# A change to a kernel

A Trainium2 kernel in raw Bass. Each change is traced through the code before it is run; then its result is given, and at the end why.

## The inputs

From the reference program:

~~~python
kernel_name = 'mk_adj_preln_d4_adj_r2_5a9217'
~~~

The reference program's inputs, by name, type and shape:

~~~text
x: float32 [2048, 128]
adj: float32 [2048, 2048]
L0_gnn_weight: float32 [128, 128]
L0_gnn_att_weight: float32 [4, 64]
L2_gnn_W: float32 [3, 128, 128]
L3_gnn_W: float32 [128, 128]
L3_gnn_a: float32 [1, 256]
~~~

## The kernel

This version passes the check below. Parts that the changes do not touch are left out, as marked.

~~~python
import concourse.bass as bass
from concourse import mybir
from contextlib import ExitStack
F32 = mybir.dt.float32
F32R = mybir.dt.float32r
I32 = mybir.dt.int32
BF16 = mybir.dt.bfloat16
ALU = mybir.AluOpType
ACT = mybir.ActivationFunctionType
AX_X = mybir.AxisListType.X
P = 128
N = 2048
T = N // P
D = 128
H = 4
F = D // H
F1 = F + 1
HALF = N // 2
HT = T // 2
BANK = 512
# ... lines 21 to 23 left out
CHUNKS = ((0, 5), (5, 10), (10, 16))
NC = len(CHUNKS)
EPS = 1e-5
TINY = 1.2e-38
KB = 1024
LOW = 1.25
def gnn_stack(nc, x, adj, w0, att0, w2, w3, a3, out):
    ctx = ExitStack()
    with ctx:
        def at(name, kb, shape, dt=F32):
            return nc.alloc_sbuf_tensor_at(name, shape, dt, offset=int((kb + LOW) * KB))
        def sem(name):
            return ctx.enter_context(nc.semaphore(name))
        A = at("A", 0, [P, T, N], BF16)
        ATr = at("ATr", 0, [P, T, HALF], F32R)
        AT = at("AT", 64, [P, T, N], BF16)
        X = at("X", 128, [P, T, D])
        WX = at("WX", 136, [P, T, WC])
        WH = WX[:, :, 0:H * F1].rearrange("p t (h f) -> p t h f", f=F1)
        B = 144.5
# ... lines 44 to 54 left out
        ub = [at(f"ub_{b}", B + 29 + 4 * b, [P, HALF]) for b in range(2)]
        vb = [at(f"vb_{b}", B + 37 + 4 * b, [P, HALF]) for b in range(2)]
# ... lines 57 to 65 stand in the diff
        ATc = [at(f"ATc_{b}", B + 39 + 0.75 * b, [P, NC, P], BF16) for b in range(2)]
        mB = [at(f"mB_{b}", [B + 42, B + 52][b], [P, H * P]) for b in range(2)]
# ... lines 68 to 74 stand in the diff
        acc = at("acc", B + 15, [P, T, PC])
# ... lines 76 to 80 left out
        den_hi = [at(f"den_hi_{b}", 136 + 8 * b, [P, T, P], F32R) for b in range(2)]
        den_lo = [at(f"den_lo_{b}", 152 + 8 * b, [P, T, P], F32R) for b in range(2)]
# ... lines 83 to 85 left out
        zb = [at(f"zb_{b}", 168 + 4 * b, [P, HT, P]) for b in range(2)]
        dv = [at(f"dv_{b}", 176 + 2 * b, [P, BANK]) for b in range(2)]
        diag3 = [at(f"diag3_{b}", 168 + 2 * b, [P, BANK]) for b in range(2)]
        cB3 = at("cB3", 180, [P, N])
        rB3 = at("rB3", 188, [P, N])
        dT = [at(f"dT_{b}", 196 + 2 * b, [P, BANK]) for b in range(2)]
        mx = [at(f"mx_{b}", 200 + 2 * b, [P, BANK]) for b in range(2)]
        XW = at("XW", 204, [P, T, D])
        uT = at("uT", 136, [P, N])
        Un = at("Un", 144, [P, T, D])
# ... lines 96 to 101 stand in the diff
            for n in shape[1:]:
                size *= n
            size = -(-size * (2 if dt == BF16 else 4) // 32) * 32
            t = nc.alloc_sbuf_tensor_at(name, shape, dt, offset=int(top[0]))
            top[0] += size
            return t
        ident = const("ident", [P, P])
        identb = const("identb", [P, P], BF16)
# ... lines 110 to 115 stand in the diff
        a3B = const("a3B", [P, 2, D])
# ... lines 117 to 122 left out
        pcol = const("pcol", [P, T, H])
        ccol = const("ccol", [P, T, H])
        cmax = const("cmax", [P, T, H])
# ... lines 126 to 134 stand in the diff
        wsum = const("wsum", [P, H, F1])
        xwc = [const(f"xwc_{b}", [P, D]) for b in range(2)]
        c3 = const("c3", [P, T])
        c3s = const("c3s", [P, T])
        r3 = const("r3", [P, T])
        inv = const("inv", [P, T])
        deg = const("deg", [P, T])
        bank = [ctx.enter_context(nc.psum_tensor(f"bank{i}", [P, BANK], F32)) for i in range(8)]
# ... lines 143 to 160 left out
        logits_ready = sem("logits_ready")
# ... lines 162 to 171 left out
        over_ready = sem("over_ready")
        over_bank = sem("over_bank")
        choice = sem("choice")
# ... lines 175 to 184 left out
        zc_exp = sem("zc_exp")
# ... lines 186 to 191 stand in the diff
        uv_free = sem("uv_free")
# ... lines 193 to 200 left out
        atr_ready = sem("atr_ready")
        half_done = sem("half_done")
        xw_cur = sem("xw_cur")
        z_ready = sem("z_ready")
        den_ready = sem("den_ready")
        lo_ready = sem("lo_ready")
        num_bank = sem("num_bank")
        num_free = sem("num_free")
        dT_ready = sem("dT_ready")
        rec_ready = sem("rec_ready")
        att_ready = sem("att_ready")
        att_free = sem("att_free")
        u_bank = sem("u_bank")
        uT_ready = sem("uT_ready")
        u_turned = sem("u_turned")
        un_ready = sem("un_ready")
        pmax = sem("pmax")
        rec_seq = sem("rec_seq")
        act_seq = sem("act_seq")
        leaky_ready = sem("leaky_ready")
        dmax = sem("dmax")
        x_final = sem("x_final")
        passed = sem("passed")
# ... lines 224 to 240 stand in the diff
                lead(it + 1, it + 1)
# ... lines 242 to 249 left out
        def steps(engine, lead, follow, turn=None):
            lead(0, 0, 0)
            for half in range(2):
                s0 = T * half
                with engine.Fori(0, HT - 1) as g:
                    for b in range(2):
                        lead(s0 + 2 * g + b + 1, 2 * g + b + 1, (b + 1) % 2)
                        follow(s0 + 2 * g + b, 2 * g + b, b, half)
                lead(s0 + T - 1, T - 1, 1)
                follow(s0 + T - 2, T - 2, 0, half)
                if half == 0:
                    if turn is not None:
                        turn()
                    lead(T, 0, 0)
                follow(s0 + T - 1, T - 1, 1, half)
# ... lines 265 to 280 left out
        def _(pool):
# ... lines 282 to 312 left out
            for q in range(4):
                ts = slice(4 * q, 4 * q + 4)
                for k, (dst, x0, x1) in enumerate((
# ... lines 316 to 323 left out
                    step.then_inc(pieces0_ready, 1)
# ... lines 325 to 331 stand in the diff
                        h = 2 * g + e
                        pool.wait_ge(oT_ready, 4 * g + 2 * e + 2)
                        nc.gpsimd.tensor_copy(whc[e][:, :, :], WH[:, :, bass.ds(h, 1), :].rearrange("p t o f -> p t (o f)")).then_inc(cur_ready, 1)
                        nc.gpsimd.tensor_copy(cc[e][:, :], c1col[:, bass.ds(h, 1), :].rearrange("p o t -> p (o t)")).then_inc(cur_ready, 1)
                        nc.gpsimd.tensor_copy(cc2[e][:, :], c2col[:, bass.ds(h, 1), :].rearrange("p o t -> p (o t)")).then_inc(cur_ready, 1)
# ... lines 337 to 343 left out
            def row_diagonals(it, b):
                for k, col in enumerate((pcol, mcol)):
# ... lines 346 to 348 left out
                    nc.gpsimd.tensor_tensor(rows[b % 2][:, k, :, :],
                                            ident[:, :].unsqueeze(1).to_broadcast([P, H, P]),
                                            col[:, bass.ds(it, 1), :].rearrange("p o h -> p (o h)").unsqueeze(2)
                                            .to_broadcast([P, H, P]), ALU.mult).then_inc(rows_ready, 1)
# ... lines 353 to 355 left out
            def less_m(it, b):
# ... lines 357 to 359 left out
                nc.gpsimd.tensor_tensor(z, z, mB[b % 2][:, :].unsqueeze(1).to_broadcast([P, NC, H * P]),
                                        ALU.subtract).then_inc(zc_less, 1)
            def by_slots():
# ... lines 363 to 369 stand in the diff
            pool.wait_ge(logits_ready, 2)
            n0 = 48
            for k in range(8):
# ... lines 373 to 405 stand in the diff
            act.dma_start(attB[:, :, :].rearrange("p h f -> p (h f)"),
# ... lines 407 to 411 left out
            def turn_h(dst, use):
                for q in range(4):
                    act.wait_ge(hT_banks, 4 * use + q + 1)
                    nc.scalar.copy(dst[:, q * BANK:(q + 1) * BANK], bank[q][:, :]).then_inc(hT_ready, 1)
# ... lines 416 to 444 left out
            def slot_logits(it, b):
# ... lines 446 to 452 left out
                for c in range(NC):
                    for h in range(H):
                        last = nc.scalar.activation(zc[b][:, c, h, :], bank[4 + 2 * (b % 2)][:, P * h:P * h + P], ACT.Identity,
                                                    bias=wc[b][:, c, H * F1 + h:H * F1 + h + 1])
# ... lines 457 to 463 left out
            def slot_exp(it, b):
                act.wait_ge(zc_less, it + 3)
                z = zc[b][:, :, :, :].rearrange("p c h i -> p (c h i)")
                nc.scalar.activation(z, z, ACT.Exp).then_inc(zc_exp, 1)
                if not isinstance(it, int) or it > 0:
                    copy_output(it - 1)
            def by_slots():
# ... lines 471 to 477 stand in the diff
                        act.wait_ge(mm_bank, base + 2 * g + b + 1)
# ... lines 479 to 482 left out
            for t in range(T):
                act.wait_ge(proj_banks, 4 + t + 1)
                nc.scalar.copy(ys[:, t, :], bank[4 + t % 4][:, 0:3 * D]).then_inc(proj_ready, 1)
# ... lines 486 to 488 left out
            for q in range(4):
                act.wait_ge(proj_banks, 4 + T + q + 1)
                nc.scalar.copy(XW[:, 4 * q:4 * q + 4, :].rearrange("p t f -> p (t f)"), bank[4 + q][:, :]).then_inc(proj_ready, 1)
            for k in range(8):
# ... lines 493 to 523 stand in the diff
            def turn_h(src, layer, use):
                pe.wait_ge(h_ready, layer + 1)
# ... lines 526 to 646 left out
            def by_slots():
                pe.wait_ge(pieces0_ready, 17)
                broadcast_rows(0, 0)
# ... lines 650 to 656 stand in the diff
                with pe.Fori(0, HT) as g:
# ... lines 658 to 683 left out
            pe.wait_ge(proj_ready, 8 + T)
# ... lines 685 to 724 stand in the diff
            done = [0]
            def then(instruction):
                done[0] += 1
                instruction.then_inc(vec, 1)
                dve.wait_ge(vec, done[0])
# ... lines 730 to 747 left out
            def split(src, dst, rest):
                then(nc.vector.tensor_copy(dst[:, :, 0:D], src))
                then(nc.vector.tensor_tensor(rest[:, :, :], src, dst[:, :, 0:D], ALU.subtract))
                then(nc.vector.tensor_copy(dst[:, :, D:2 * D], rest[:, :, :]))
                nc.vector.tensor_tensor(dst[:, :, 2 * D:3 * D], rest[:, :, :], dst[:, :, D:2 * D],
                                        ALU.subtract).then_inc(pieces_ready, 1)
# ... lines 754 to 760 left out
            nc.vector.tensor_tensor(W2[:, 0, :], W2[:, 0, :], W2[:, 2, :], ALU.subtract).then_inc(w2_ready, 1)
# ... lines 762 to 767 left out
            for k, col in enumerate((pcol, ccol)):
                then(nc.vector.tensor_tensor(pr, WH[:, :, :, 0:F],
                                             attB[:, :, F * k:F * k + F].unsqueeze(1).to_broadcast([P, T, H, F]), ALU.mult))
# ... lines 771 to 777 stand in the diff
                dve.wait_ge(bc_copied, 4 * h + 4)
# ... lines 779 to 781 left out
            for it in range(T):
# ... lines 783 to 788 left out
                nc.vector.tensor_scalar(some[:, it, :], bank[6 + it % 2][:, 0:T], 0.0, None,
                                        ALU.is_gt).then_inc(some_ready, 1)
# ... lines 791 to 795 left out
            then(nc.vector.tensor_tensor(cmax[:, :, :], cmax[:, :, :],
                                         cmin[:, :].unsqueeze(1).to_broadcast([P, T, H]), ALU.add))
# ... lines 798 to 808 stand in the diff
            dve.wait_ge(rank_bank, 2)
# ... lines 810 to 816 stand in the diff
            nc.vector.tensor_scalar(dense[:, :], bank[5][:, 0:1], 0.0, None, ALU.is_gt).then_inc(choice, 1)
# ... lines 818 to 823 stand in the diff
                then(nc.vector.reciprocal(tcol[:, :, :].unsqueeze(3), o[:, :, :, F:F1]))
                then(nc.vector.tensor_tensor(o[:, :, :, 0:F], o[:, :, :, 0:F],
                                             tcol[:, :, :].unsqueeze(3).to_broadcast([P, T, H, F]), ALU.mult))
# ... lines 827 to 832 stand in the diff
                        for half in range(2):
# ... lines 834 to 874 left out
            def by_slots():
# ... lines 876 to 880 left out
            def counted(part):
                def run():
# ... lines 883 to 889 stand in the diff
            dve.wait_ge(mm_copied, T + 2)
# ... lines 891 to 901 left out
            def narrow(half, tiles):
                for kt in tiles:
                    nc.vector.tensor_copy(ATr[:, kt, :], AT[:, kt, HALF * half:HALF * half + HALF]).then_inc(atr_ready, 1)
# ... lines 905 to 917 left out
            for k, col in enumerate((c3, r3)):
                then(nc.vector.tensor_tensor(pr3[:, :, :], XW[:, :, :],
                                             a3B[:, k:k + 1, :].to_broadcast([P, T, D]), ALU.mult))
# ... lines 921 to 949 stand in the diff
            join(acc3, s3[1])
            nc.vector.tensor_tensor(X[:, :, :], X[:, :, :], s3[1][:, :, :], ALU.add).then_inc(x_final, 1)
# ... lines 952 to 967 left out
~~~

## The check

Each version is built for the chip and then run in the instruction-level simulator with its race detector on. The run must end, and the outputs must be finite and agree with the reference within bounds. A version can fail by a data race, a semaphore race, a deadlock, NaN or inf, wrong values, a read of memory that it has not written, or a refusal by the build. The simulator fills memory that was never written with NaN and refuses most reads of bytes that still belong to an earlier tile.

## Change 1, to the kernel above

~~~diff
--- before.py
+++ after.py
@@ -57,9 +57,9 @@
         pb = [at(f"pb_{b}", B + 45 + 4 * b, [P, HALF]) for b in range(2)]
         diag = [at(f"diag_{b}", B + 53 + 2 * b, [P, BANK]) for b in range(2)]
         O = at("O", B + 57, [P, T, H, F1])
+        pmcol, p2col, c2col = (at(name, B + 65.5 + 0.25 * k, [P, H, T]) for k, name in enumerate(("pmcol", "p2col", "c2col")))
         Oc = at("Oc", 136, [P, T, H, F1])
         slots = at("slots", B + 16, [P, T, T])
-        slotb = at("slotb", B + 40.5, [P, T, T], BF16)
         G = [at(f"G_{b}", B + 4 * b, [P, T, P], BF16) for b in range(2)]
         zc = [at(f"zc_{b}", B + 8 + 6 * b, [P, NC, H, P]) for b in range(4)]
         wc = [at(f"wc_{b}", B + 32 + 1.75 * b, [P, NC, WC]) for b in range(4)]
@@ -68,7 +68,6 @@
         rows = [at(f"rows_{b}", B + 44 + 4 * b, [P, 2, H, P]) for b in range(2)]
         rest0 = at("rest0", B + 52, [P, 4, WC])
         tri = at("tri", B + 54.25, [P, P], BF16)
-        iota = at("iota", B + 54.5, [P, P], BF16)
         some = at("some", B + 54.75, [P, T, T], BF16)
         whp = at("whp", B + 55.25, [P, T, 3, WC], BF16)
         Os = at("Os", B + 29, [P, T, H, F1])
@@ -96,6 +95,14 @@
         acc3 = at("acc3", 152, [P, T, PC])
         pcs3 = at("pcs3", 176.5, [P, T, PW], BF16)
         s3 = [at("s3_0", 189, [P, T, D]), at("s3_1", 197, [P, T, D])]
+        denc = [at(f"denc_{b}", 24 * b, [P, NC, N]) for b in range(2)]
+        dTc = [at(f"dTc_{b}", 48 + 8 * b, [P, T, P]) for b in range(2)]
+        G3 = [at(f"G3_{b}", 136 + 4 * b, [P, T, P], BF16) for b in range(2)]
+        yc = [[at(f"yc_{b}{c}", 152 + 8 * b + 2 * c, [P, BANK]) for c in range(4)] for b in range(2)]
+        E01 = at("E01", 168, [P, N])
+        Eb = at("Eb", 176, [P, T, P], BF16)
+        ATc3 = [at(f"ATc3_{b}", 196 + 1.5 * b, [P, NC, P]) for b in range(2)]
+        tc = [at(f"tc_{b}", 199 + 2 * b, [P, BANK]) for b in range(2)]
         top = [(LOW + 212.5) * KB]
         def const(name, shape, dt=F32):
             size = 1
@@ -110,6 +117,14 @@
         ones = const("ones", [P, P])
         zeros = const("zeros", [P, P], BF16)
         onesb = const("onesb", [P, P], BF16)
+        slotb = const("slotb", [P, T, T], BF16)
+        iota = const("iota", [P, P], BF16)
+        rp = const("rp", [P, T, 3], BF16)
+        rc = [const(f"rc_{b}", [P, NC]) for b in range(2)]
+        er = [const(f"er_{b}", [P, NC]) for b in range(2)]
+        mk = const("mk", [P, T])
+        over3 = const("over3", [P, 1])
+        dense3 = const("dense3", [P, 1], I32)
         over = const("over", [P, 1])
         dense = const("dense", [P, 1], I32)
         W3 = const("W3", [P, D])
@@ -126,9 +141,6 @@
         mcol = const("mcol", [P, T, H])
         tcol = const("tcol", [P, T, H])
         cmin = const("cmin", [P, H])
-        pmcol = const("pmcol", [P, H, T])
-        p2col = const("p2col", [P, H, T])
-        c2col = const("c2col", [P, H, T])
         c1col = const("c1col", [P, H, T])
         cc = [const(f"cc_{e}", [P, T]) for e in range(2)]
         cc2 = [const(f"cc2_{e}", [P, T]) for e in range(2)]
@@ -186,6 +198,26 @@
         pc_ready = sem("pc_ready")
         pc_used = sem("pc_used")
         oc_copied = sem("oc_copied")
+        e01_ready = sem("e01_ready")
+        rp_ready = sem("rp_ready")
+        g3_ready = sem("g3_ready")
+        g3_used = sem("g3_used")
+        rc_seq = sem("rc_seq")
+        e3_copied = sem("e3_copied")
+        er_ready = sem("er_ready")
+        u3_ready = sem("u3_ready")
+        denc_ready = sem("denc_ready")
+        num3_bank = sem("num3_bank")
+        ln_ready = sem("ln_ready")
+        y_ready = sem("y_ready")
+        t_ready = sem("t_ready")
+        s_ready = sem("s_ready")
+        z3_ready = sem("z3_ready")
+        z3_leaky = sem("z3_leaky")
+        dT3_ready = sem("dT3_ready")
+        att3_ready = sem("att3_ready")
+        att3_used = sem("att3_used")
+        un3_kept = sem("un3_kept")
         guard_ready = sem("guard_ready")
         cur_ready = sem("cur_ready")
         uv_ready = sem("uv_ready")
@@ -224,17 +256,29 @@
         stored = sem("stored")
         CREDIT = {uv_free: 2, p_free: 2, oT_ready: 4, o_turned: 2, o_kept: 2, at_copied: 4, mm_copied: 2,
                   some_ready: 2, gathered: 2, w_copied: 2, e_copied: 2, rows_bank: 4, zc_less: 2, pc_ready: 4,
+                  g3_used: 2, e3_copied: 2, num3_bank: 8, t_ready: 4, att3_ready: 8, att3_used: 8, un3_kept: 2,
                   pc_used: 4, zc_ready: 2, num_bank: 4, num_free: 4, att_ready: 2, att_free: 2}
         def apart(engine):
             engine.sem_inc(passed, 1)
-        def choose(engine, by_slots, over_all):
-            engine.wait_ge(choice, 2)
-            flag = engine.alloc_register("dense_" + str(engine.engine).split(".")[-1])
-            engine.reg_load(flag, dense[0:1, 0:1])
+        def choose(engine, layer, by_slots, over_all):
+            first = layer == 0
+            engine.wait_ge(choice, 2 if first else 3)
+            flag = engine.alloc_register(f"dense_{layer}_" + str(engine.engine).split(".")[-1])
+            engine.reg_load(flag, (dense if first else dense3)[0:1, 0:1])
             with engine.If_ne(flag, 0):
                 over_all()
             with engine.Else():
                 by_slots()
+        def sweep(engine, tile_step):
+            for it in range(2):
+                tile_step(it, it)
+            with engine.Fori(1, HT - 1) as g:
+                for b in range(2):
+                    tile_step(2 * g + b, b)
+            for it in range(T - 2, T):
+                tile_step(it, it % 2)
+        def within(it, ahead):
+            return not isinstance(it, int) or 0 <= it + ahead < T
         def rounds(engine, lead, follow):
             lead(0, 0)
             for it in range(2):
@@ -325,7 +369,7 @@
                     count += 1
                     pool.wait_ge(pieces0_ready, count)
             def over_all():
-                pool.wait_ge(guard_ready, 1)
+                pool.wait_ge(guard_ready, 5)
                 pool.wait_ge(bc_copied, 16)
                 with pool.Fori(0, 2) as g:
                     for e in range(2):
@@ -363,7 +407,7 @@
                 row_diagonals(0, 0)
                 rounds(pool, next_diagonals, less_m)
                 pool.sem_inc(diag_ready, 32)
-            choose(pool, by_slots, over_all)
+            choose(pool, 0, by_slots, over_all)
             rstd_of(1)
             rstd_of(2)
             rstd_of(3)
@@ -373,33 +417,57 @@
                 diagonal(diag3[k % 2], (c3, r3)[k // 4][:, 4 * (k % 4):4 * (k % 4) + 4], n0 + k)
             pool.wait_ge(bc_bank, n0 + 8)
             pool.wait_ge(bc_copied, n0 + 8)
-            def z_step(jt, s=None):
-                for q in range(2):
-                    if s is not None:
-                        pool.wait_ge(lo_ready, 2 * s + q + 1)
-                        if not isinstance(s, int):
-                            apart(pool)
-                    nc.gpsimd.tensor_tensor(zb[q][:, :, :],
-                                            cB3[:, bass.ds(jt * P, P)].unsqueeze(1).to_broadcast([P, HT, P]),
-                                            r3[:, HT * q:HT * q + HT].unsqueeze(2).to_broadcast([P, HT, P]),
-                                            ALU.add).then_inc(z_ready, 1)
-            def lo_step(s, jt, b):
-                for q in range(2):
-                    pool.wait_ge(den_ready, 2 * s + q + 1)
-                    qs = slice(HT * q, HT * q + HT)
-                    nc.gpsimd.tensor_tensor(den_lo[b][:, qs, :], zb[q][:, :, :], den_hi[b][:, qs, :].bitcast(F32),
-                                            ALU.subtract).then_inc(lo_ready, 1)
-                if isinstance(jt, int) and jt == T - 1:
-                    if s == T - 1:
-                        z_step(0, s)
-                else:
-                    z_step(jt + 1, s)
-            def att_step(s, jt, b, half):
-                for c in range(2):
-                    pool.wait_ge(rec_ready, 2 * s + c + 1)
-                    nc.gpsimd.tensor_tensor(mx[c][:, :], dT[c][:, :], mx[c][:, :], ALU.mult).then_inc(att_ready, 1)
-            z_step(0)
-            steps(pool, lo_step, att_step)
+            def over_all3():
+                def z_step(jt, s=None):
+                    for q in range(2):
+                        if s is not None:
+                            pool.wait_ge(lo_ready, 2 * s + q + 1)
+                            if not isinstance(s, int):
+                                apart(pool)
+                        nc.gpsimd.tensor_tensor(zb[q][:, :, :],
+                                                cB3[:, bass.ds(jt * P, P)].unsqueeze(1).to_broadcast([P, HT, P]),
+                                                r3[:, HT * q:HT * q + HT].unsqueeze(2).to_broadcast([P, HT, P]),
+                                                ALU.add).then_inc(z_ready, 1)
+                def lo_step(s, jt, b):
+                    for q in range(2):
+                        pool.wait_ge(den_ready, 2 * s + q + 1)
+                        qs = slice(HT * q, HT * q + HT)
+                        nc.gpsimd.tensor_tensor(den_lo[b][:, qs, :], zb[q][:, :, :], den_hi[b][:, qs, :].bitcast(F32),
+                                                ALU.subtract).then_inc(lo_ready, 1)
+                    if isinstance(jt, int) and jt == T - 1:
+                        if s == T - 1:
+                            z_step(0, s)
+                    else:
+                        z_step(jt + 1, s)
+                def att_step(s, jt, b, half):
+                    for c in range(2):
+                        pool.wait_ge(rec_ready, 2 * s + c + 1)
+                        nc.gpsimd.tensor_tensor(mx[c][:, :], dT[c][:, :], mx[c][:, :], ALU.mult).then_inc(att_ready, 1)
+                z_step(0)
+                steps(pool, lo_step, att_step)
+            def z3(it, b):
+                pool.wait_ge(att3_ready, 4 * it + 4)
+                if not isinstance(it, int):
+                    apart(pool)
+                nc.gpsimd.tensor_tensor(dTc[b][:, :, :], rB3[:, bass.ds(it * P, P)].unsqueeze(1).to_broadcast([P, T, P]),
+                                        c3[:, :].unsqueeze(2).to_broadcast([P, T, P]), ALU.add).then_inc(z3_ready, 1)
+            def att3(it, b, c):
+                pool.wait_ge(dT3_ready, it + 1)
+                pool.wait_ge(s_ready, 4 * it + c + 1)
+                nc.gpsimd.tensor_tensor(yc[b][c][:, :], yc[b][c][:, :],
+                                        dTc[b][:, 4 * c:4 * c + 4, :].rearrange("p j i -> p (j i)"),
+                                        ALU.mult).then_inc(att3_ready, 1)
+            def tile3(it, b):
+                if within(it, 1):
+                    z3(it + 1, 1 - b)
+                att3(it, b, 0)
+                att3(it, b, 1)
+                att3(it, b, 2)
+                att3(it, b, 3)
+            def by_slots3():
+                z3(0, 0)
+                sweep(pool, tile3)
+            choose(pool, 3, by_slots3, over_all3)
         @block.scalar
         def _(act):
             act.dma_start(W0[:, :], w0).then_inc(w_loaded, 16)
@@ -471,7 +539,7 @@
                 rounds(act, slot_logits, slot_exp)
                 copy_output(T - 1)
                 act.sem_inc(bc_copied, 32)
-            choose(act, by_slots, over_all)
+            choose(act, 0, by_slots, over_all)
             def products(dst, base):
                 with act.Fori(0, HT) as g:
                     for b in range(2):
@@ -493,31 +561,69 @@
                 act.wait_ge(bc_bank, 48 + k + 1)
                 nc.scalar.copy((cB3, rB3)[k // 4][:, (k % 4) * BANK:(k % 4 + 1) * BANK], bank[4 + k % 2][:, :]).then_inc(bc_copied, 1)
             act.wait_ge(bc_copied, 56)
-            def den_step(s, jt, b):
-                act.wait_ge(num_bank, 2 * s + 2)
-                for q in range(2):
-                    z = zb[q][:, :, :]
-                    act.wait_ge(leaky_ready, 2 * s + q + 1)
-                    nc.scalar.activation(z, z, ACT.Exp).then_inc(act_seq, 1)
-                    act.wait_ge(act_seq, 2 * s + q + 1)
-                    nc.scalar.copy(den_hi[b][:, HT * q:HT * q + HT, :], z).then_inc(den_ready, 1)
-            def dT_step(s, jt, b, half):
-                for c in range(2):
-                    act.wait_ge(att_ready, 2 * s + c + 1)
-                    apart(act)
-                    lo = HALF * half + BANK * c
-                    nc.scalar.activation(dT[c][:, :], rB3[:, lo:lo + BANK], ACT.Exp, bias=c3[:, bass.ds(jt, 1)])
-                    nc.scalar.activation(dv[c][:, :], rB3[:, lo:lo + BANK], ACT.Exp, bias=c3s[:, bass.ds(jt, 1)],
-                                         scale=0.01).then_inc(dT_ready, 1)
-                act.wait_ge(att_free, s + 1)
-                nc.scalar.copy(xwc[b][:, :], XW[:, bass.ds(jt, 1), :].rearrange("p o f -> p (o f)")).then_inc(xw_cur, 1)
-            steps(act, den_step, dT_step)
-            for q in range(4):
-                act.wait_ge(u_bank, q + 1)
-                nc.scalar.copy(uT[:, q * BANK:(q + 1) * BANK], bank[4 + q][:, :]).then_inc(uT_ready, 1)
-            for q in range(4):
-                act.wait_ge(u_turned, q + 1)
-                nc.scalar.copy(Un[:, 4 * q:4 * q + 4, :].rearrange("p t f -> p (t f)"), bank[q][:, :]).then_inc(un_ready, 1)
+            def over_all3():
+                def den_step(s, jt, b):
+                    act.wait_ge(num_bank, 2 * s + 2)
+                    for q in range(2):
+                        z = zb[q][:, :, :]
+                        act.wait_ge(leaky_ready, 2 * s + q + 1)
+                        nc.scalar.activation(z, z, ACT.Exp).then_inc(act_seq, 1)
+                        act.wait_ge(act_seq, 2 * s + q + 1)
+                        nc.scalar.copy(den_hi[b][:, HT * q:HT * q + HT, :], z).then_inc(den_ready, 1)
+                def dT_step(s, jt, b, half):
+                    for c in range(2):
+                        act.wait_ge(att_ready, 2 * s + c + 1)
+                        apart(act)
+                        lo = HALF * half + BANK * c
+                        nc.scalar.activation(dT[c][:, :], rB3[:, lo:lo + BANK], ACT.Exp, bias=c3[:, bass.ds(jt, 1)])
+                        nc.scalar.activation(dv[c][:, :], rB3[:, lo:lo + BANK], ACT.Exp, bias=c3s[:, bass.ds(jt, 1)],
+                                             scale=0.01).then_inc(dT_ready, 1)
+                    act.wait_ge(att_free, s + 1)
+                    nc.scalar.copy(xwc[b][:, :], XW[:, bass.ds(jt, 1), :].rearrange("p o f -> p (o f)")).then_inc(xw_cur, 1)
+                steps(act, den_step, dT_step)
+                for q in range(4):
+                    act.wait_ge(u_bank, q + 1)
+                    nc.scalar.copy(uT[:, q * BANK:(q + 1) * BANK], bank[4 + q][:, :]).then_inc(uT_ready, 1)
+                for q in range(4):
+                    act.wait_ge(u_turned, q + 1)
+                    nc.scalar.copy(Un[:, 4 * q:4 * q + 4, :].rearrange("p t f -> p (t f)"), bank[q][:, :]).then_inc(un_ready, 1)
+            def exp_er(it, b):
+                act.wait_ge(e3_copied, it + 3)
+                if within(it, -2):
+                    act.wait_ge(denc_ready, 3 * it - 3)
+                nc.scalar.activation(er[b][:, :], rc[b][:, :], ACT.Exp, scale=0.01).then_inc(er_ready, 1)
+            def exp_u(it, b, c):
+                act.wait_ge(e3_copied, it + 3)
+                act.wait_ge(num3_bank, 4 * it + 4)
+                nc.scalar.activation(denc[b][:, c, :], cB3[:, :], ACT.Exp, bias=rc[b][:, c:c + 1]).then_inc(u3_ready, 1)
+            def exp_ln(it, b, c):
+                n = 4 * it + c
+                act.wait_ge(num3_bank, n + 9)
+                act.wait_ge(att3_used, n + 1)
+                nc.scalar.activation(yc[b][c][:, :], bank[c][:, :], ACT.Ln).then_inc(ln_ready, 1)
+                act.wait_ge(ln_ready, n + 1)
+                nc.scalar.activation(yc[b][c][:, :], yc[b][c][:, :], ACT.Exp, scale=-1.0).then_inc(y_ready, 1)
+            def exp_dT(it, b):
+                act.wait_ge(z3_leaky, it + 1)
+                z = dTc[b][:, :, :].rearrange("p j i -> p (j i)")
+                nc.scalar.activation(z, z, ACT.Exp).then_inc(dT3_ready, 1)
+            def tile3(it, b):
+                if within(it, 1):
+                    exp_er(it + 1, 1 - b)
+                for c in range(4):
+                    if within(it, 1) and c < NC:
+                        exp_u(it + 1, 1 - b, c)
+                    exp_ln(it, b, c)
+                if within(it, 1):
+                    exp_dT(it + 1, 1 - b)
+            def by_slots3():
+                nc.scalar.activation(E01[:, :], cB3[:, :], ACT.Exp, scale=0.01).then_inc(e01_ready, 1)
+                exp_er(0, 0)
+                for c in range(NC):
+                    exp_u(0, 0, c)
+                exp_dT(0, 0)
+                sweep(act, tile3)
+            choose(act, 3, by_slots3, over_all3)
             products(acc3, 3 * T)
         @block.tensor
         def _(pe):
@@ -650,7 +756,7 @@
                 gather(0, 0)
                 rounds(pe, prepare, slot_output)
                 pe.sem_inc(bc_bank, 32)
-            choose(pe, by_slots, over_all)
+            choose(pe, 0, by_slots, over_all)
             def product(adjacency, pieces, number):
                 pe.wait_ge(pieces_ready, number + 1)
                 base = T * number
@@ -685,40 +791,89 @@
             for k in range(8):
                 broadcast(diag3, 48 + k, k % 2)
             pe.wait_ge(bc_copied, 56)
-            for c in range(4):
-                last = nc.tensor.matmul(bank[4 + c][:, :], zeros[:, :], zeros[:, 0:1].to_broadcast([P, BANK]),
-                                        start=True, stop=False)
-            def num_step(s, jt, b):
-                pe.wait_ge(lo_ready, 2 * s + 2)
-                pe.wait_ge(num_free, 2 * s + 2)
-                for kt in range(T):
-                    if isinstance(s, int) and s % T == 0:
-                        pe.wait_ge(atr_ready, s + kt + 1)
-                    for part, den in enumerate((den_hi, den_lo)):
-                        for c in range(2):
-                            last = nc.tensor.matmul(bank[2 * b + c][:, :], den[b][:, kt, :],
-                                                    ATr[:, kt, BANK * c:BANK * c + BANK],
-                                                    start=kt == 0 and part == 0, stop=kt == T - 1 and part == 1)
-                            if kt == T - 1 and part == 1:
-                                last.then_inc(num_bank, 1)
-            def u_step(s, jt, b, half):
-                pe.wait_ge(xw_cur, s + 1)
-                for c in range(2):
-                    pe.wait_ge(att_ready, 2 * s + c + 3)
-                    last = nc.tensor.matmul(bank[4 + 2 * half + c][:, :], xwc[b][:, :], mx[c][:, :], start=False,
-                                            stop=False)
-                last.then_inc(att_free, 1)
-            steps(pe, num_step, u_step)
-            for c in range(4):
-                nc.tensor.matmul(bank[4 + c][:, :], zeros[:, :], zeros[:, 0:1].to_broadcast([P, BANK]),
-                                 start=False, stop=True).then_inc(u_bank, 1)
-            pe.wait_ge(num_free, 4 * T + 4)
-            for t in range(T):
-                pe.wait_ge(uT_ready, t // 4 + 1)
-                last = nc.tensor.transpose(bank[t // 4][:, P * (t % 4):P * (t % 4) + P], uT[:, P * t:P * t + P],
-                                           ident[:, :])
-                if t % 4 == 3:
-                    last.then_inc(u_turned, 1)
+            pe.wait_ge(over_ready, 2)
+            nc.tensor.matmul(bank[7][:, 0:1], ones[:, :], over3[:, :], start=True, stop=True).then_inc(over_bank, 1)
+            def over_all3():
+                for c in range(4):
+                    last = nc.tensor.matmul(bank[4 + c][:, :], zeros[:, :], zeros[:, 0:1].to_broadcast([P, BANK]),
+                                            start=True, stop=False)
+                def num_step(s, jt, b):
+                    pe.wait_ge(lo_ready, 2 * s + 2)
+                    pe.wait_ge(num_free, 2 * s + 2)
+                    for kt in range(T):
+                        if isinstance(s, int) and s % T == 0:
+                            pe.wait_ge(atr_ready, s + kt + 1)
+                        for part, den in enumerate((den_hi, den_lo)):
+                            for c in range(2):
+                                last = nc.tensor.matmul(bank[2 * b + c][:, :], den[b][:, kt, :],
+                                                        ATr[:, kt, BANK * c:BANK * c + BANK],
+                                                        start=kt == 0 and part == 0, stop=kt == T - 1 and part == 1)
+                                if kt == T - 1 and part == 1:
+                                    last.then_inc(num_bank, 1)
+                def u_step(s, jt, b, half):
+                    pe.wait_ge(xw_cur, s + 1)
+                    for c in range(2):
+                        pe.wait_ge(att_ready, 2 * s + c + 3)
+                        last = nc.tensor.matmul(bank[4 + 2 * half + c][:, :], xwc[b][:, :], mx[c][:, :], start=False,
+                                                stop=False)
+                    last.then_inc(att_free, 1)
+                steps(pe, num_step, u_step)
+                for c in range(4):
+                    nc.tensor.matmul(bank[4 + c][:, :], zeros[:, :], zeros[:, 0:1].to_broadcast([P, BANK]),
+                                     start=False, stop=True).then_inc(u_bank, 1)
+                pe.wait_ge(num_free, 4 * T + 4)
+                for t in range(T):
+                    pe.wait_ge(uT_ready, t // 4 + 1)
+                    last = nc.tensor.transpose(bank[t // 4][:, P * (t % 4):P * (t % 4) + P], uT[:, P * t:P * t + P],
+                                               ident[:, :])
+                    if t % 4 == 3:
+                        last.then_inc(u_turned, 1)
+            def gather3(it, b):
+                pe.wait_ge(g3_ready, it + 1)
+                pe.wait_ge(e3_copied, it + 1)
+                for c, (first, end) in enumerate(CHUNKS):
+                    for jt in range(first, end):
+                        nc.tensor.matmul(bank[4 + b][:, P * c:P * c + P], G3[b][:, jt, :],
+                                         AT[:, jt, bass.ds(it * P, P)], start=jt == first, stop=jt == end - 1 and c > 0)
+                    if c == 0:
+                        nc.tensor.matmul(bank[4 + b][:, 0:P], Eb[:, bass.ds(it, 1), :].rearrange("p o s -> p (o s)"),
+                                         identb[:, :], start=False, stop=True)
+                    for jt in range(first, end):
+                        last = nc.tensor.matmul(bank[4 + b][:, P * NC + 3 * c:P * NC + 3 * c + 3], G3[b][:, jt, :],
+                                                rp[:, jt, :], start=jt == first, stop=jt == end - 1)
+                last.then_inc(g3_used, 1)
+            def num3(it, b, c):
+                pe.wait_ge(denc_ready, 3 * it + 3)
+                pe.wait_ge(t_ready, 4 * it + c + 1)
+                for k in range(4):
+                    j0 = P * (4 * c + k)
+                    for part in range(NC):
+                        last = nc.tensor.matmul(bank[c][:, P * k:P * k + P], denc[b][:, part, j0:j0 + P],
+                                                ATc3[b][:, part, :], start=part == 0, stop=part == NC - 1)
+                last.then_inc(num3_bank, 1)
+            def u3(it, b, c):
+                pe.wait_ge(att3_ready, 4 * it + c + 9)
+                if c == 0:
+                    pe.wait_ge(un3_kept, it + 1)
+                for k in range(4):
+                    last = nc.tensor.matmul(bank[6 + b][:, 0:D], yc[b][c][:, P * k:P * k + P], XW[:, 4 * c + k, :],
+                                            start=c == 0 and k == 0, stop=c == 3 and k == 3)
+                last.then_inc(att3_used, 1)
+            def tile3(it, b):
+                for c in range(4):
+                    num3(it, b, c)
+                    if within(it, -1):
+                        u3(it - 1, 1 - b, c)
+                if within(it, 2):
+                    gather3(it + 2, b)
+            def by_slots3():
+                pe.wait_ge(rp_ready, 5)
+                gather3(0, 0)
+                gather3(1, 1)
+                sweep(pe, tile3)
+                for c in range(4):
+                    u3(T - 1, 1, c)
+            choose(pe, 3, by_slots3, over_all3)
             product(AT, pcs3, 3)
         @block.vector
         def _(dve):
@@ -771,7 +926,7 @@
                 then(nc.vector.tensor_reduce(col[:, :, :], pr, AX_X, ALU.add))
             then(nc.vector.tensor_copy(c1col[:, :, :].rearrange("p h t -> p t h"), ccol[:, :, :]))
             then(nc.vector.tensor_copy(WX[:, :, H * F1:WC], ccol[:, :, :]))
-            nc.vector.tensor_scalar(c2col[:, :, :], c1col[:, :, :], 0.2, None, ALU.mult).then_inc(logits_ready, 1)
+            dve.sem_inc(logits_ready, 1)
             dve.wait_ge(wsum_bank, 1)
             nc.vector.tensor_copy(wsum[:, :, :].rearrange("p h f -> p (h f)"), bank[7][:, 0:H * F1]).then_inc(wsum_ready, 1)
             for h in range(H):
@@ -798,11 +953,7 @@
             then(nc.vector.tensor_tensor(cmax[:, :, :], cmax[:, :, :], pcol[:, :, :], ALU.add))
             then(nc.vector.tensor_scalar(tcol[:, :, :], cmax[:, :, :], 0.2, None, ALU.mult))
             then(nc.vector.tensor_tensor(mcol[:, :, :], cmax[:, :, :], tcol[:, :, :], ALU.max))
-            then(nc.vector.tensor_tensor(pmcol[:, :, :].rearrange("p h t -> p t h"), pcol[:, :, :], mcol[:, :, :],
-                                         ALU.subtract))
-            then(nc.vector.tensor_scalar(tcol[:, :, :], pcol[:, :, :], 0.2, None, ALU.mult))
-            nc.vector.tensor_tensor(p2col[:, :, :].rearrange("p h t -> p t h"), tcol[:, :, :], mcol[:, :, :],
-                                    ALU.subtract).then_inc(guard_ready, 1)
+            dve.sem_inc(guard_ready, 1)
             dve.wait_ge(rank_bank, 1)
             nc.vector.tensor_copy(iota[:, :], bank[5][:, 0:P]).then_inc(iota_ready, 1)
             dve.wait_ge(iota_ready, 1)
@@ -810,7 +961,7 @@
             then(nc.vector.tensor_tensor(slots[:, :, :], bank[4][:, 0:T * T].rearrange("p (i j) -> p i j", j=T),
                                          some[:, :, :], ALU.mult))
             then(nc.vector.tensor_reduce(over[:, :], slots[:, :, :].rearrange("p i j -> p (i j)"), AX_X, ALU.max))
-            then(nc.vector.tensor_scalar(over[:, :], over[:, :], float(P), None, ALU.is_gt))
+            then(nc.vector.tensor_scalar(over[:, :], over[:, :], float(P - 1), None, ALU.is_gt))
             dve.sem_inc(over_ready, 1)
             nc.vector.tensor_copy(slotb[:, :, :], slots[:, :, :]).then_inc(choice, 1)
             dve.wait_ge(over_bank, 1)
@@ -818,6 +969,8 @@
             def finish(o):
                 Ow, Osw = (t[:, :, :, :].rearrange("p t h f -> p t (h f)") for t in (o, Os))
                 then(nc.vector.tensor_scalar(tcol[:, :, :].unsqueeze(3), o[:, :, :, F:F1], 0.0, None, ALU.is_equal))
+                then(nc.vector.tensor_scalar(mk[:, :], tcol[:, :, 0:1].rearrange("p t o -> p (t o)"), 1.0, None,
+                                             ALU.subtract))
                 then(nc.vector.tensor_tensor(Os[:, :, :, :], tcol[:, :, :].unsqueeze(3).to_broadcast([P, T, H, F1]),
                                              wsum[:, :, :].unsqueeze(1).to_broadcast([P, T, H, F1]), ALU.mult))
                 then(nc.vector.tensor_tensor(Ow, Ow, Osw, ALU.add))
@@ -827,6 +980,15 @@
                 X4 = X[:, :, :].rearrange("p t (h f) -> p t h f", h=H)
                 then(nc.vector.tensor_tensor(X4, X4, o[:, :, :, 0:F], ALU.add))
             def over_all():
+                nc.vector.tensor_scalar(p2col[:, :, :].rearrange("p h t -> p t h"), pcol[:, :, :], 0.2, None,
+                                        ALU.mult).then_inc(guard_ready, 1)
+                nc.vector.tensor_tensor(pmcol[:, :, :].rearrange("p h t -> p t h"), pcol[:, :, :], mcol[:, :, :],
+                                        ALU.subtract).then_inc(guard_ready, 1)
+                nc.vector.tensor_scalar(c2col[:, :, :], c1col[:, :, :], 0.2, None, ALU.mult).then_inc(guard_ready, 1)
+                dve.wait_ge(guard_ready, 4)
+                nc.vector.tensor_tensor(p2col[:, :, :].rearrange("p h t -> p t h"),
+                                        p2col[:, :, :].rearrange("p h t -> p t h"), mcol[:, :, :],
+                                        ALU.subtract).then_inc(guard_ready, 1)
                 dve.wait_ge(at_copied, 2 * T + 4)
                 with dve.Fori(0, 2) as g:
                     for e in range(2):
@@ -883,7 +1045,7 @@
                     done[0] = before
                     part()
                 return run
-            choose(dve, counted(by_slots), counted(over_all))
+            choose(dve, 0, counted(by_slots), counted(over_all))
             layernorm(1, h1)
             then(nc.vector.memset(pcs[:, :, 3 * D:PW], 1.0))
             split(h1[:, :, :], pcs, s1)
@@ -921,29 +1083,121 @@
                 last = nc.vector.tensor_reduce(col[:, :], pr3[:, :, :], AX_X, ALU.add)
                 then(last)
             nc.vector.tensor_scalar(c3s[:, :], c3[:, :], 0.01, None, ALU.mult).then_inc(logits_ready, 1)
-            def leaky_step(s, jt, b):
-                for q in range(2):
-                    dve.wait_ge(z_ready, 2 * s + q + 1)
-                    nc.vector.scalar_tensor_tensor(zb[q][:, :, :], zb[q][:, :, :], 0.01, zb[q][:, :, :], ALU.mult,
-                                                   ALU.max).then_inc(leaky_ready, 1)
-            def rec_step(s, jt, b, half):
-                dve.wait_ge(att_free, s + 2)
-                for c in range(2):
-                    dve.wait_ge(num_bank, 2 * s + c + 5)
-                    nc.vector.tensor_scalar(mx[c][:, :], bank[2 * b + c][:, :], TINY, None, ALU.max).then_inc(rec_seq, 1)
-                    dve.wait_ge(dT_ready, 2 * s + c + 1)
-                    nc.vector.tensor_tensor(dT[c][:, :], dT[c][:, :], dv[c][:, :], ALU.max).then_inc(dmax, 1)
-                    dve.wait_ge(dmax, 2 * s + c + 1)
-                    nc.vector.scalar_tensor_tensor(dT[c][:, :], bank[2 * b + c][:, :], 0.0, dT[c][:, :],
-                                                   ALU.not_equal, ALU.mult).then_inc(num_free, 1)
-                    dve.wait_ge(rec_seq, 2 * s + c + 1)
-                    dve.wait_ge(num_free, 2 * s + c + 5)
-                    nc.vector.reciprocal(mx[c][:, :], mx[c][:, :]).then_inc(rec_ready, 1)
-            def second_half():
-                dve.wait_ge(num_bank, 2 * T + 4)
-                narrow(1, range(T))
-            steps(dve, leaky_step, rec_step, second_half)
-            dve.wait_ge(un_ready, 4)
+            then(nc.vector.tensor_tensor(inv[:, :], c3[:, :], c3[:, :], ALU.mult))
+            then(nc.vector.tensor_tensor(deg[:, :], r3[:, :], r3[:, :], ALU.mult))
+            then(nc.vector.tensor_tensor(inv[:, :], inv[:, :], deg[:, :], ALU.max))
+            then(nc.vector.tensor_reduce(over3[:, :], inv[:, :], AX_X, ALU.max))
+            then(nc.vector.tensor_scalar(over3[:, :], over3[:, :], 100.0, None, ALU.is_gt))
+            nc.vector.tensor_tensor(over3[:, :], over3[:, :], over[:, :], ALU.max).then_inc(over_ready, 1)
+            dve.wait_ge(over_bank, 2)
+            nc.vector.tensor_scalar(dense3[:, :], bank[7][:, 0:1], 0.0, None, ALU.is_gt).then_inc(choice, 1)
+            def over_all3():
+                def leaky_step(s, jt, b):
+                    for q in range(2):
+                        dve.wait_ge(z_ready, 2 * s + q + 1)
+                        nc.vector.scalar_tensor_tensor(zb[q][:, :, :], zb[q][:, :, :], 0.01, zb[q][:, :, :], ALU.mult,
+                                                       ALU.max).then_inc(leaky_ready, 1)
+                def rec_step(s, jt, b, half):
+                    dve.wait_ge(att_free, s + 2)
+                    for c in range(2):
+                        dve.wait_ge(num_bank, 2 * s + c + 5)
+                        nc.vector.tensor_scalar(mx[c][:, :], bank[2 * b + c][:, :], TINY, None, ALU.max).then_inc(rec_seq, 1)
+                        dve.wait_ge(dT_ready, 2 * s + c + 1)
+                        nc.vector.tensor_tensor(dT[c][:, :], dT[c][:, :], dv[c][:, :], ALU.max).then_inc(dmax, 1)
+                        dve.wait_ge(dmax, 2 * s + c + 1)
+                        nc.vector.scalar_tensor_tensor(dT[c][:, :], bank[2 * b + c][:, :], 0.0, dT[c][:, :],
+                                                       ALU.not_equal, ALU.mult).then_inc(num_free, 1)
+                        dve.wait_ge(rec_seq, 2 * s + c + 1)
+                        dve.wait_ge(num_free, 2 * s + c + 5)
+                        nc.vector.reciprocal(mx[c][:, :], mx[c][:, :]).then_inc(rec_ready, 1)
+                def second_half():
+                    dve.wait_ge(num_bank, 2 * T + 4)
+                    narrow(1, range(T))
+                steps(dve, leaky_step, rec_step, second_half)
+                dve.wait_ge(un_ready, 4)
+            def one_hot3(it, b):
+                dve.wait_ge(g3_used, it + 1)
+                if not isinstance(it, int):
+                    apart(dve)
+                nc.vector.tensor_tensor(G3[b][:, :, :], iota[:, :].unsqueeze(1).to_broadcast([P, T, P]),
+                                        slotb[:, bass.ds(it, 1), :].rearrange("p o j -> p (o j)").unsqueeze(2)
+                                        .to_broadcast([P, T, P]), ALU.is_equal).then_inc(g3_ready, 1)
+            def edges3(it, b):
+                dve.wait_ge(g3_used, it + 3)
+                dve.wait_ge(num3_bank, 4 * it + 4)
+                nc.vector.tensor_copy(ATc3[b][:, :, :].rearrange("p c i -> p (c i)"), bank[4 + b][:, 0:NC * P])
+                pieces = bank[4 + b][:, NC * P:NC * P + 3 * NC].rearrange("p (c k) -> p c k", k=3)
+                r_of = rc[b][:, :].unsqueeze(2)
+                if within(it, -2):
+                    dve.wait_ge(u3_ready, 3 * it - 3)
+                nc.vector.tensor_copy(r_of, pieces[:, :, 2:3]).then_inc(rc_seq, 1)
+                dve.wait_ge(rc_seq, 3 * it + 1)
+                nc.vector.tensor_tensor(r_of, r_of, pieces[:, :, 1:2], ALU.add).then_inc(rc_seq, 1)
+                dve.wait_ge(rc_seq, 3 * it + 2)
+                nc.vector.tensor_tensor(r_of, r_of, pieces[:, :, 0:1], ALU.add).then_inc(rc_seq, 1)
+                dve.wait_ge(rc_seq, 3 * it + 3)
+                dve.sem_inc(e3_copied, 1)
+            def den3(it, b, c):
+                dve.wait_ge(er_ready, it + 1)
+                dve.wait_ge(u3_ready, 3 * it + c + 1)
+                nc.vector.scalar_tensor_tensor(denc[b][:, c, :], E01[:, :], er[b][:, c:c + 1], denc[b][:, c, :],
+                                               ALU.mult, ALU.max).then_inc(denc_ready, 1)
+            def newton3(it, b, c):
+                n = 4 * it + c
+                dve.wait_ge(y_ready, n + 1)
+                if not isinstance(n, int) or n >= 2:
+                    dve.wait_ge(s_ready, n - 1)
+                nc.vector.tensor_tensor(tc[c % 2][:, :], bank[c][:, :], yc[b][c][:, :], ALU.mult).then_inc(t_ready, 1)
+                dve.wait_ge(t_ready, n + 5)
+                nc.vector.scalar_tensor_tensor(yc[b][c][:, :], tc[c % 2][:, :], 2.0, yc[b][c][:, :], ALU.subtract,
+                                               ALU.mult).then_inc(s_ready, 1)
+            def leaky3(it, b):
+                dve.wait_ge(z3_ready, it + 1)
+                z = dTc[b][:, :, :].rearrange("p j i -> p (j i)")
+                nc.vector.scalar_tensor_tensor(z, z, 0.01, z, ALU.mult, ALU.max).then_inc(z3_leaky, 1)
+            def keep3(it, b):
+                dve.wait_ge(att3_used, 4 * it + 12)
+                if not isinstance(it, int):
+                    apart(dve)
+                nc.vector.tensor_tensor(Un[:, bass.ds(it, 1), :].rearrange("p o f -> p (o f)"), bank[6 + b][:, 0:D],
+                                        mk[:, bass.ds(it, 1)].to_broadcast([P, D]), ALU.mult).then_inc(un3_kept, 1)
+            def tile3(it, b):
+                if within(it, 1):
+                    edges3(it + 1, 1 - b)
+                for c in range(4):
+                    if within(it, 1):
+                        if c < NC:
+                            den3(it + 1, 1 - b, c)
+                        else:
+                            leaky3(it + 1, 1 - b)
+                    newton3(it, b, c)
+                    if c == 1 and within(it, 2):
+                        one_hot3(it + 2, b)
+                if within(it, -1):
+                    keep3(it - 1, 1 - b)
+            def by_slots3():
+                nc.vector.tensor_copy(rp[:, :, 0:1], r3[:, :].unsqueeze(2)).then_inc(rp_ready, 1)
+                nc.vector.memset(Eb[:, :, :], 0.0).then_inc(rp_ready, 1)
+                dve.wait_ge(rp_ready, 2)
+                nc.vector.tensor_tensor(r3[:, :].unsqueeze(2), r3[:, :].unsqueeze(2), rp[:, :, 0:1],
+                                        ALU.subtract).then_inc(rp_ready, 1)
+                dve.wait_ge(rp_ready, 3)
+                nc.vector.tensor_copy(rp[:, :, 1:2], r3[:, :].unsqueeze(2)).then_inc(rp_ready, 1)
+                nc.vector.tensor_scalar(Eb[:, :, P - 1:P], mk[:, :].unsqueeze(2), 1.0, None, ALU.add)
+                dve.wait_ge(rp_ready, 4)
+                nc.vector.tensor_tensor(rp[:, :, 2:3], r3[:, :].unsqueeze(2), rp[:, :, 1:2],
+                                        ALU.subtract).then_inc(rp_ready, 1)
+                one_hot3(0, 0)
+                one_hot3(1, 1)
+                edges3(0, 0)
+                dve.wait_ge(e01_ready, 1)
+                for c in range(NC):
+                    den3(0, 0, c)
+                leaky3(0, 0)
+                sweep(dve, tile3)
+                keep3(T - 1, 1)
+                dve.wait_ge(un3_kept, T + 2)
+            choose(dve, 3, by_slots3, over_all3)
             then(nc.vector.memset(pcs3[:, :, 3 * D:PW], 1.0))
             split(Un[:, :, :], pcs3, s3[0])
             dve.wait_ge(mm_copied, 4 * T + 2)
~~~

### Trace

1. Hunks in order.
   - SBUF map: pmcol/p2col/c2col move to B+65.5. slotb and iota leave the B region. Layer-3 buffers denc, dTc, G3, yc, E01, Eb, ATc3, tc are added.
   - Constants: slotb, iota, rp, rc, er, mk, over3, dense3 are added and three [P,H,T] removed.
   - Twenty semaphores and their credits; `choose` takes a layer; `sweep` and `within` are new.
   - Pool, Activation, PE and Vector: the old layer-3 code becomes `over_all3`, `by_slots3` is new, and layer-0 guard work moves into `over_all`.
   - Vector: threshold P-1, mk in `finish`, over3/dense3.

2. Space and overlap, in KB.
   - denc 0-24 and 24-48, dTc 48-64, AT 64-128, X 128-136, G3 136-144, Un 144-152, yc 152-168, E01 168-176.
   - Eb 176-180, cB3 180-188, rB3 188-196, ATc3 196-199, tc 199-203, XW 204-212. These are disjoint.
   - Constants start at 213.75 KB = 218880, leaving 10496 bytes to 224 KiB. Added: 512+256+96+64+64+64+32+32 = 1120. Removed: 768. The printed constants sum to 8224, so lines 117 to 122 may hold about 2,200. They are left out, so no total can be formed.

3. Do denc and dTc collide with ATr (0-64), which Vector fills in `narrow`? Pool and Activation enter after `choice` reaches 3, raised by a later Vector instruction, and Vector is strict FIFO. diag3 (168-172) was read by PE before the copies counted by `bc_copied` 56, which Activation waits for before E01. Both close there.

4. pmcol at B+65.5 lies inside whp, B+55.25 to B+68 (16·3·136·2 = 13056 bytes). In `over_all`, Vector writes p2col straight after choice. Are Pool's pieces, which count `pieces0_ready`, finished by then? No wait on it is printed in that branch. It matters only when some chunk needs more than 127 slots. The draw is not printed, and the kernel is built around the slot path; `by_slots` never reads these three. A residual risk.

5. guard_ready: one `sem_inc` after `then(mcol)`, three increments, wait 4, a fifth; Pool waits 5. logits_ready's `sem_inc` follows a `then`, which waits for completion. Counts agree.

6. Threshold. The old test `> P` implies slots 1..128. With `> P - 1` the used slots are 1..127 and column 127 is free. `Eb[:, :, P - 1:P] = mk + 1` is 1 for an isolated node, and the product with identb adds that 1 at the free slot, column 127 of `Eb`. Its r is 0, so the sum is exp(leaky(c_j)), nonzero, and Ln stays finite. mk is -1 for a connected node and 0 for an isolated one. Newton forms (t-2)·y = -y(2-t), and `keep3` multiplies by mk, giving the right sign.

7. Orientation. num3 contracts slots: denc [s,j] with ATc3 [s,i] gives [j,i], as in the dense form. yc [j,i] against XW [j,f] gives [i,f], directly Un. `max(E01*er, exp(c+r))` equals exp of a leaky slope 0.01. r3 is split into three bf16 pieces and gathered by one-hot; a copy and two adds restore it. r3 is overwritten only after `over_bank` 2, behind `bc_copied` 56 and so behind Pool's diagonals.

8. First trips.
   - one_hot3(0) and (1) pass on g3_used 1 and 2 (credit 2). PE waits rp_ready 5: increments are rp0, memset, subtract, rp1, rp2, five in all. Eb's last column is written before the fifth on the same FIFO and after the memset's wait.
   - gather3(0) and (1) need e3_copied 1 and 2, both credit.
   - edges3(0) needs g3_used 3 and num3_bank 4 (credit 8). exp_er(0) needs e3_copied 3. den3(0,c) needs u3_ready c+1. z3(0) needs att3_ready 4 of 8. leaky3(0) and exp_dT(0) follow.

9. Tile 0: edges3(1) needs g3_used 4 and num3_bank 8. num3(0,0) needs denc_ready 3 and t_ready 1. exp_ln(0,0) needs num3_bank 9. newton3 waits t_ready 5 = credit 4 + 1. Before newton3(0,3), leaky3(1) needs z3(1), which waits att3_ready 8, all credit. gather3(2) needs g3_ready 3 and e3_copied 3. No cycle.

10. Middle, it=6: edges3(7) waits g3_used 10 (gather 7, issued in PE tile 5), num3_bank 32 (num3(5) done) and u3_ready 18 (exp_u(5) done). exp_ln(6,0) waits att3_used 25 = 8+17, u3(4,0), so yc[0][0] is free. num3(6,0) waits t_ready 25 = 4+21, newton of tile 5. z3(7) waits att3_ready 32, att3(5,3). u3(5,0) waits un3_kept 6 = 2+4, keep3(3), which frees bank 7. Each reuse is covered.

11. Last: Fori(1,7) ends at it=13, with one_hot3(15). Tile 14 does edges3(15). Tile 15 does only num3, newton3 and keep3(14). PE ends with u3(15). keep3(15) waits 4·15+12 = 72 = 8+64, and un3_kept reaches 18 = T+2. The pcs3 and s3 writes over Eb, cB3 and rB3 come after that, with every reader behind att3_used.

12. PSUM. Banks 0-3 go PE, then Ln on Activation, then Vector after y_ready, then PE after t_ready. Banks 4/5 alternate gather and edges, and 6/7 alternate u3 and keep. Could a start in bank 4+b destroy an open sum? Groups there run one after another, and the Trainium skill's PSUM page says a first matmul clears bits over the bank, not data. Chunk 0 stays open only until the Eb product, with no start in between. Columns reach 384+9 = 393.

13. Operands. PSUM appears once per Vector instruction. Pool touches only SBUF. gather3 is bf16 with bf16, num3 and u3 fp32 with fp32. `tcol[:, :, 0:1].rearrange("p t o -> p (t o)")` merges a unit dimension after a stride of 4; it is one expressible step, though the builder's treatment is not printed.

14. inv and deg become scratch before layer 3's `join`. `join` is left out; layer 3 fills its own ones column (`pcs3[:, :, 3 * D:PW]`), which suggests the degree is formed anew. `then`'s count is untouched by either layer-3 branch, since neither calls it.

15. Weighing. No fault is certain on the slot path: counts, reuse and signs agree. Open points are the hidden constants, `join`'s use of inv, and the dense-branch overlap with whp. The riskiest new access is Activation overwriting yc[b][c], closed by `act.wait_ge(att3_used, n + 1)`. The forecast is a pass.

Verdict before the run: it passes the check (chance of passing: 75 in 100).

### Result

The version passed the check.

## Why change 1 passed

A near version was refused by the build:

~~~text
AssertionError: tensor_tensor on nc.gpsimd: is_equal with in0 dt.bfloat16, in1 dt.bfloat16 and out dt.bfloat16 has no Pool-engine datapath: with a floating-point out the Pool engine runs only pow, or add, subtract and mult on floating-point inputs (neuron-cc: NCC_IBIR766 "the Pool engine only supports pow/add/subtract/mult for float TensorTensor", or NCC_IXCG966 / NCC_IXCG083 when in0 is a 32- or 64-bit integer); use nc.vector.tensor_tensor
  line 481, in _: choose(pool, 3, by_slots3, over_all3)
  line 271, in choose: by_slots()
  line 477, in by_slots3: one_hot3(0, 0)
  line 452, in one_hot3: nc.gpsimd.tensor_tensor(G3[b][:, :, :], iota[:, :].unsqueeze(1).to_broadcast([P, T, P]),
~~~

From that version to this one:

~~~diff
--- before.py
+++ after.py
@@ -446,11 +446,4 @@
                 z_step(0)
                 steps(pool, lo_step, att_step)
-            def one_hot3(it, b):
-                pool.wait_ge(g3_used, it + 1)
-                if not isinstance(it, int):
-                    apart(pool)
-                nc.gpsimd.tensor_tensor(G3[b][:, :, :], iota[:, :].unsqueeze(1).to_broadcast([P, T, P]),
-                                        slotb[:, bass.ds(it, 1), :].rearrange("p o j -> p (o j)").unsqueeze(2)
-                                        .to_broadcast([P, T, P]), ALU.is_equal).then_inc(g3_ready, 1)
             def z3(it, b):
                 pool.wait_ge(att3_ready, 4 * it + 4)
@@ -470,11 +463,7 @@
                 att3(it, b, 0)
                 att3(it, b, 1)
-                if within(it, 2):
-                    one_hot3(it + 2, b)
                 att3(it, b, 2)
                 att3(it, b, 3)
             def by_slots3():
-                one_hot3(0, 0)
-                one_hot3(1, 1)
                 z3(0, 0)
                 sweep(pool, tile3)
@@ -847,9 +836,10 @@
                         nc.tensor.matmul(bank[4 + b][:, P * c:P * c + P], G3[b][:, jt, :],
                                          AT[:, jt, bass.ds(it * P, P)], start=jt == first, stop=jt == end - 1 and c > 0)
-                        last = nc.tensor.matmul(bank[4 + b][:, P * NC + 3 * c:P * NC + 3 * c + 3], G3[b][:, jt, :],
-                                                rp[:, jt, :], start=jt == first, stop=jt == end - 1)
                     if c == 0:
                         nc.tensor.matmul(bank[4 + b][:, 0:P], Eb[:, bass.ds(it, 1), :].rearrange("p o s -> p (o s)"),
                                          identb[:, :], start=False, stop=True)
+                    for jt in range(first, end):
+                        last = nc.tensor.matmul(bank[4 + b][:, P * NC + 3 * c:P * NC + 3 * c + 3], G3[b][:, jt, :],
+                                                rp[:, jt, :], start=jt == first, stop=jt == end - 1)
                 last.then_inc(g3_used, 1)
             def num3(it, b, c):
@@ -1126,4 +1116,11 @@
                 steps(dve, leaky_step, rec_step, second_half)
                 dve.wait_ge(un_ready, 4)
+            def one_hot3(it, b):
+                dve.wait_ge(g3_used, it + 1)
+                if not isinstance(it, int):
+                    apart(dve)
+                nc.vector.tensor_tensor(G3[b][:, :, :], iota[:, :].unsqueeze(1).to_broadcast([P, T, P]),
+                                        slotb[:, bass.ds(it, 1), :].rearrange("p o j -> p (o j)").unsqueeze(2)
+                                        .to_broadcast([P, T, P]), ALU.is_equal).then_inc(g3_ready, 1)
             def edges3(it, b):
                 dve.wait_ge(g3_used, it + 3)
@@ -1175,4 +1172,6 @@
                             leaky3(it + 1, 1 - b)
                     newton3(it, b, c)
+                    if c == 1 and within(it, 2):
+                        one_hot3(it + 2, b)
                 if within(it, -1):
                     keep3(it - 1, 1 - b)
@@ -1189,4 +1188,6 @@
                 nc.vector.tensor_tensor(rp[:, :, 2:3], r3[:, :].unsqueeze(2), rp[:, :, 1:2],
                                         ALU.subtract).then_inc(rp_ready, 1)
+                one_hot3(0, 0)
+                one_hot3(1, 1)
                 edges3(0, 0)
                 dve.wait_ge(e01_ready, 1)
~~~

The first risk is where the one-hot compare runs. The near version issued it as `nc.gpsimd.tensor_tensor(G3[b]..., ALU.is_equal)` with bf16 inputs and output. The build's message gives the rule: with a floating-point out, Pool runs only pow, or add, subtract and mult on floating-point inputs. The passing version issues the same operands as `nc.vector.tensor_tensor`. Pool's slot path keeps only `ALU.add` in `z3` and `ALU.mult` in `att3`, both fp32. The counts survive the move: `one_hot3` still waits `g3_used` at `it + 1`, raises `g3_ready` once per tile, and comes before `edges3(0, 0)`.

The near diff also changes `gather3`, which the message does not reach (not run). There the rp matmuls stood inside the same `jt` loop, so each chunk's first rp matmul, with `start=jt == first`, fell between the first and second matmuls of that chunk's open sum. The Trainium skill's PSUM page says a first matmul clears the written bits of the whole bank in its quadrants. The second matmul of each chunk's sum would then have overwritten the first one's term instead of adding to it. In the passing order each chunk's sum is complete before its rp matmuls start, and `Eb` closes chunk 0's with `stop=True`.

On a chip. No chip run of this version is shown, and a pass in the simulator leaves that open.

The trace in hindsight. The forecast was right. Step 12 decided the bank order: "with no start in between". Steps 8 to 11 close the semaphore reuse. Step 13 checked Pool's memories but never its ALU operations, which is the rule that refused the near version. Step 11 is false in "Tile 15 does only num3, newton3 and keep3(14)": PE also issues `u3(14, 0, c)`, Activation four `exp_ln`, and Pool four `att3`. Steps 2 and 14 left the hidden constants and `join` open; the pass settles that the space fits and that reusing `inv` and `deg` does no damage in the check. Step 4's whp overlap stays in the passing version, and which branch ran is not printed.

To carry over. When elementwise work is placed on Pool, check the ALU operation and dtypes against what Pool runs, besides the memory. When a new product joins an open PSUM sum, check that no start in that bank and its quadrants falls between them.
